# A change to a kernel

A Trainium2 kernel in raw Bass. Each change is traced through the code before it is run; then its result is given, and at the end why.

## The inputs

From the reference program:

~~~python
kernel_name = 'mk_perceiver_d2_seqx_r2_9aad09'
~~~

The reference program's inputs, by name, type and shape:

~~~text
x: float32 [16, 64, 512]
ctx_512: float32 [16, 1601, 256]
L0_xattn_Wq: float32 [512, 512]
L0_xattn_bq: float32 [512]
L0_xattn_Wk: float32 [256, 512]
L0_xattn_bk: float32 [512]
L0_xattn_Wv: float32 [256, 512]
L0_xattn_bv: float32 [512]
L0_xattn_Wo: float32 [512, 512]
L0_xattn_bo: float32 [512]
L0_attn_W_logA: float32 [16, 1, 32]
L0_attn_b_logA: float32 [16, 1]
L0_attn_W_XBC: float32 [16, 160, 32]
L0_attn_b_XBC: float32 [16, 160]
L0_attn_W_gate: float32 [16, 32, 32]
L0_attn_b_gate: float32 [16, 32]
L0_attn_W_out: float32 [512, 512]
L0_attn_b_out: float32 [512]
L0_ffn_router_w: float32 [16, 512]
L0_ffn_router_b: float32 [16]
L0_ffn_w1: float32 [2048, 512]
L0_ffn_b1: float32 [2048]
L0_ffn_w2: float32 [512, 2048]
L0_ffn_b2: float32 [512]
L1_xattn_Wq: float32 [512, 512]
L1_xattn_bq: float32 [512]
L1_xattn_Wk: float32 [256, 512]
L1_xattn_bk: float32 [512]
L1_xattn_Wv: float32 [256, 512]
L1_xattn_bv: float32 [512]
L1_attn_Wq: float32 [512, 64]
L1_attn_Wk: float32 [512, 64]
L1_attn_Wv: float32 [512, 512]
L1_ffn_w_gate: float32 [1536, 512]
L1_ffn_w_up: float32 [1536, 512]
L1_ffn_w_down: float32 [512, 1536]
~~~

## The kernel

This version passes the check below. Parts that the changes do not touch are left out, as marked.

~~~python
from contextlib import ExitStack
import numpy as np
import concourse.bass as bass
from concourse import mybir
F32 = mybir.dt.float32
BF16 = mybir.dt.bfloat16
ALU = mybir.AluOpType
ACT = mybir.ActivationFunctionType
AX = mybir.AxisListType.X
P = 128
B, L, D = 16, 64, 512
TOK = B * L
NT = TOK // P
KD = D // P
NK, CD = 1601, 256
KC = CD // P
# ... lines 17 to 29 left out
WKW = (2 * NROW - 1) * ROWS
# ... lines 31 to 33 left out
ROUND = 12582912.0
# ... lines 35 to 37 left out
class Kit:
    def __init__(self, nc, d, out):
        self.nc, self.d, self.out = nc, d, out
        self.used = []
        self.stats = None
        self.scratch = {n: nc.dram_tensor(f"parts_{n}", (P, 2, WCOLS), BF16, kind="Internal").ap()
                        for n in Dequant.MATRICES}
    def sb(self, ctx, name, shape, dt=F32):
        return ctx.enter_context(self.nc.sbuf_tensor(name, shape, dt))
    def ps(self, ctx, name, shape, dt=F32):
        return ctx.enter_context(self.nc.psum_tensor(name, shape, dt))
    def sem(self, ctx, name):
        self.used.append(self.nc.alloc_semaphore(name=name))
        return self.used[-1]
# ... lines 52 to 63 left out
    def __init__(self, k, ctx, name, x, ident, banks, xT, loaded=None, xhat=None, split=None):
        self.split = split
        self.x, self.ident, self.banks, self.xT = x, ident, banks, xT
        self.loaded = loaded
        self.stats = k.sb(ctx, name + "_stats", [P, NT, 6]) if loaded else k.stats
        self.meanvar = k.sb(ctx, name + "_meanvar", [P, NT, 2])
        self.rstd = k.sb(ctx, name + "_rstd", [P, NT, 1])
        self.xhat = k.sb(ctx, name + "_xhat", [P, NT, D]) if xhat is None else xhat
        self.s_stats = k.sem(ctx, name + "_stats_done")
        self.small = k.sb(ctx, name + "_small", [P, 4, NT])
        self.s_var = k.sem(ctx, name + "_var_done")
        self.s_root = k.sem(ctx, name + "_root_done")
        self.s_hat = k.sem(ctx, name + "_xhat_done")
        self.s_low = k.sem(ctx, name + "_low_done")
        self.s_turned = k.sem(ctx, name + "_turned")
        self.s_xT = k.sem(ctx, name + "_xT_done")
    def on_vector(self, dve):
        before = NT if self.loaded else 0
# ... lines 82 to 123 left out
    def low_on_vector(self, dve):
        for t in range(NT):
            c = slice(t * P, (t + 1) * P)
            dve.wait_ge(self.s_xT, t + 1)
            dve.tensor_tensor(self.split[1][:, :, c], self.xT[:, :, c], self.split[0][:, :, c],
                              ALU.subtract).then_inc(self.s_low, 1)
# ... lines 130 to 134 left out
        block = ctx.enter_context(nc.Block())
# ... lines 136 to 154 left out
def cross0_queries(k, ident, qT, wk, wv, bk):
    nc, d = k.nc, k.d
    with ExitStack() as ctx:
# ... lines 158 to 164 left out
        banks = [k.ps(ctx, f"q0_bank{n}", [P, 512]) for n in range(4)]
# ... lines 166 to 172 left out
        s_hi = k.sem(ctx, "q0_hi_done")
        s_lo = k.sem(ctx, "q0_lo_done")
        norm = Norm(k, ctx, "q0", x, ident, banks[0:2], xT,
                    lambda t: (s_x, 16) if t < NT // 2 else (s_x2, 16))
        block = ctx.enter_context(nc.Block())
        xv = d["x"].rearrange("(t p) n -> p t n", p=P)
        groups = [(m, c) for m in range(KD) for c in range(TOK // 512)]
        @block.sync
        def _(sp):
            sp.dma_start(x[:, 0:NT // 2, :], xv[:, 0:NT // 2, :]).then_inc(s_x, 16)
            sp.dma_start(x[:, NT // 2:NT, :], xv[:, NT // 2:NT, :]).then_inc(s_x2, 16)
            sp.dma_start(wq[:], d["L0_xattn_Wq"].rearrange("(j p) n -> p j n", p=P)).then_inc(s_w, 16)
            sp.dma_start(bq[:], d["L0_xattn_bq"]).then_inc(s_w, 16)
            sp.dma_start(wkf[:], d["L0_xattn_Wk"].rearrange("(j p) n -> p j n", p=P)).then_inc(s_wkv, 16)
            sp.dma_start(wvf[:], d["L0_xattn_Wv"].rearrange("(j p) n -> p j n", p=P)).then_inc(s_wkv, 16)
            sp.dma_start(bk[:], d["L0_xattn_bk"]).then_inc(s_wkv, 16)
            sp.wait_ge(s_wkv, 48)
        @block.vector
        def _(dve):
# ... lines 192 to 198 left out
            for n, (m, c) in enumerate(groups):
# ... lines 200 to 203 left out
                src = qf[:, n % 2, :].rearrange("p (b q) -> p b q", q=L)
# ... lines 205 to 209 left out
        def _(act):
            norm.on_scalar(nc, act)
        @block.tensor
        def _(pe):
            norm.on_tensor(pe)
            pe.wait_ge(s_w, 32)
            pe.wait_ge(norm.s_xT, NT)
            for n, (m, c) in enumerate(groups):
                if n >= 2:
                    pe.wait_ge(s_qf, n - 1)
                for j in range(KD):
                    last = pe.matmul(banks[2 + n % 2][:], wq[:, j, m * P:(m + 1) * P],
                                     xT[:, j, 512 * c:512 * c + 512], start=(j == 0), stop=(j == KD - 1))
                last.then_inc(s_q, 1)
# ... lines 224 to 230 left out
RING = 3
EXP_AFTER = 2
def batch_plan(project, first):
    slots = []
    for p in range(NPAIR):
        proj = list(range(*SLICES[p])) if project else []
        turn = not (p == 0 and first)
# ... lines 238 to 241 left out
        steps += [("pv", 0)] if turn else []
        steps += [("proj", n) for n in proj[3:]]
        steps += [("turn", 3), ("pv", 1)] if turn else []
        if p == 1 and not first:
            steps += [("out", 0)]
        slots.append(steps)
    return slots
def last_plan():
    return [[("late", 2), ("late", 3), ("turn", 0), ("turn", 1), ("turn", 2), ("pv", 0), ("turn", 3), ("pv", 1)],
# ... lines 251 to 256 left out
PLAN_LAST = last_plan()
# ... lines 258 to 264 stand in the diff
        chi = k.sb(ctx, "x0_ctx_hi", [P, KC, NKP], BF16)
# ... lines 266 to 268 left out
        v = k.sb(ctx, "x0_v", [P, 2, 2, len(PTILES), D], BF16)
# ... lines 270 to 292 left out
        exp_done = k.sem(ctx, "x0_exp_done")
# ... lines 294 to 299 stand in the diff
            do(0, 0, PLAN_FIRST, NPROJ)
# ... lines 301 to 305 left out
        def _(sp):
            def load_chunk(b, c, ready):
# ... lines 308 to 310 left out
                src = ctxT[:, b, :, n0:n0 + n] if isinstance(b, int) else \
                    ctxT[:, bass.ds(b, 1), :, n0:n0 + n].rearrange("p a j n -> p (a j) n")
                sp.dma_start(stage[:, c % 2, :, 0:n], src).then_inc(ctx_in[c % 2], 16)
            def load_queries(b, par, free):
                if free is not None:
                    sp.wait_ge(s_done, free)
                for a in range(4):
                    src = qT[32 * a:32 * a + 32, b] if isinstance(b, int) else \
                        qT[32 * a:32 * a + 32, bass.ds(b, 1)].rearrange("p a h m q -> p (a h) m q")
                    for r in range(4):
                        sp.dma_start(qp[32 * r:32 * r + 32, par, a], src).then_inc(qp_in[par], 16)
# ... lines 322 to 330 left out
            load_chunk(1, 2, 5)
# ... lines 332 to 337 stand in the diff
                    load_queries(b + 1, u % 2, 8 * b)
# ... lines 339 to 342 left out
            for b in (B - 3, B - 2):
                load_queries(b + 1, (b + 1) % 2, 8 * b)
                load_chunk(b + 1, 2, 4 * b + 5)
                load_chunk(b + 1, 3, 4 * b + 6)
# ... lines 347 to 352 stand in the diff
                for e in steps:
# ... lines 354 to 359 left out
        def _(pool):
# ... lines 361 to 365 left out
            def low_part(b, c):
                n = QUARTERS[c][1]
                at = slice(QW * c, QW * c + n)
                pool.wait_ge(chi_done, 4 * b + c + 1)
                pool.tensor_tensor(clo[:, :, at], stage[:, c % 2, :, 0:n], chi[:, :, at],
                                   ALU.subtract).then_inc(clo_done, 1)
# ... lines 372 to 387 left out
        def by_vector(plan, r):
            slot = next(p for p, e, r_ in ring_events(plan) if r_ == r)
            groups = [r_ for p, e, r_ in ring_events(plan) if p == slot and r_ is not None]
# ... lines 391 to 401 left out
        def _(pe):
# ... lines 403 to 407 left out
            def project(n, b_next, par, r, base):
# ... lines 409 to 412 left out
                bank = ring[r % RING]
# ... lines 414 to 547 left out
        def _(dve):
# ... lines 549 to 577 left out
            def batch(b, par, plan, base):
                for p, steps in enumerate(plan):
# ... lines 580 to 583 left out
                    for p_, e, r in ring_events(plan):
# ... lines 585 to 590 left out
                        elif e[0] == "turn":
# ... lines 592 to 597 left out
                            dve.tensor_tensor(pT[0:kw, 1, e[1], 0:n], ring[r % RING][0:kw, 0:n], pT[0:kw, 0, e[1], 0:n],
                                              ALU.subtract).then_inc(ring_free, 1)
                        elif e[0] == "out":
                            dve.wait_ge(hi_done, base + (r + 1))
                            tok = bass.ds(L * (b - 1), L) if not isinstance(b, int) else slice(L * (b - 1), L * b)
                            dve.tensor_tensor(catT[:, :, :, tok], ot[:].rearrange("p (a h q) -> p a h q", a=2, h=2),
                                              bvT[:].rearrange("p (a h) -> p a h", a=2).unsqueeze(3).broadcast_to([P, 2, 2, L]),
                                              ALU.add).then_inc(ring_free, 1)
                        elif e == ("pv", 0):
# ... lines 607 to 620 left out
                    project_lo(n, 0, n, n + 1)
# ... lines 622 to 653 stand in the diff
                for i in range(4):
# ... lines 655 to 673 stand in the diff
            for t in range(NT):
                dve.wait_ge(s_x, t + 1)
# ... lines 676 to 682 stand in the diff
    with ExitStack() as ctx:
# ... lines 684 to 689 left out
        wO = k.sb(ctx, "m_wO", [P, KD, D])
# ... lines 691 to 693 left out
        bX = k.sb(ctx, "m_bX", [P, D])
        bA = k.sb(ctx, "m_bA", [P, H])
        bO = k.sb(ctx, "m_bO", [P, D])
        part_rows = slice(0, 64 + H)
# ... lines 698 to 715 left out
        banks = [k.ps(ctx, f"m_bank{n}", [P, 512]) for n in range(8)]
# ... lines 717 to 736 left out
        s_y = k.sem(ctx, "m_y_full")
# ... lines 738 to 740 left out
        s_out = k.sem(ctx, "m_out")
        norm = Norm(k, ctx, "m", x, ident, banks[0:2], xT)
        yg = norm.xhat[:].rearrange("p t n -> p (t n)").rearrange("p (g n) -> p g n", g=KD)
        block = ctx.enter_context(nc.Block())
# ... lines 745 to 747 left out
        def _(pool):
            for w in (wB, wC, wX, wG, wA):
                pool.memset(w[:], 0.0).then_inc(s_zero, 1)
            pool.memset(la3[:], 0.0).then_inc(s_zero, 1)
            pool.memset(sel, 0.0).then_inc(s_zero, 1)
            pool.wait_ge(s_zero, 7)
            for n in range(3):
                if n:
                    pool.wait_ge(s_sel, n)
                pool.affine_select(out=sel, in_=sel, compare_op=ALU.not_equal, fill=1.0, base=-32 * n,
                                   pattern=[[-1, H], [0, P]], channel_multiplier=1).then_inc(s_sel, 1)
        @block.sync
        def _(sp):
            for dst, n in ((bB, "L0_attn_bB"), (bC, "L0_attn_bC"), (bG, "L0_attn_bG")):
                sp.dma_start(dst[:], d[n]).then_inc(s_b, 16)
            for dst, n in ((bX, "L0_attn_bX"), (bA, "L0_attn_bA"), (bO, "L0_attn_bO")):
                sp.dma_start(dst[:], d[n].partition_broadcast(P)).then_inc(s_b, 16)
            sp.dma_start(wO[:], d["L0_attn_W_out"].rearrange("(g p) n -> p g n", p=P)).then_inc(s_b, 16)
            sp.wait_ge(s_zero, 5)
            for a in range(4):
                r = slice(32 * a, 32 * a + 32)
                c = slice(NS * (a % 2), NS * (a % 2) + NS)
                sp.dma_start(wB[r, a // 2::2, c], d["L0_attn_WB"][:, a::4, :]).then_inc(s_w, 16)
                sp.dma_start(wC[r, a // 2::2, c], d["L0_attn_WC"][:, a::4, :]).then_inc(s_w, 16)
                sp.dma_start(wX[r, :, r], d["L0_attn_WX"][:, a::4, :]).then_inc(s_w, 16)
                sp.dma_start(wG[r, :, r], d["L0_attn_WG"][:, a::4, :]).then_inc(s_w, 16)
                sp.dma_start(wA[r, a::H + 4], d["L0_attn_WA"][:, a::4], allow_slow_non_contiguous=True).then_inc(s_w, 16)
            sp.wait_ge(s_w, 16 * 20)
            sp.wait_ge(s_b, 16 * 7)
# ... lines 777 to 939 left out
class Split:
    WIDTH = 2048
    def __init__(self, k, ctx, name, pieces):
        self.nc, self.pieces = k.nc, pieces
        self.stage = k.sb(ctx, name + "_stage", [P, 2, self.WIDTH])
        self.s_in = [k.sem(ctx, f"{name}_in{n}") for n in range(2)]
        self.s_hi = k.sem(ctx, name + "_hi_done")
        self.s_lo = k.sem(ctx, name + "_lo_done")
# ... lines 948 to 950 left out
    def on_sync(self, sp):
        for n, (src, _, _) in enumerate(self.pieces):
            if n >= 2:
                sp.wait_ge(self.s_lo, n - 1)
            sp.dma_start(self.view(n), src).then_inc(self.s_in[n % 2], 16)
    def high_on_scalar(self, act, which):
        for n in which:
            act.wait_ge(self.s_in[n % 2], 16 * (n // 2 + 1))
            self.nc.scalar.copy(self.pieces[n][1], self.view(n)).then_inc(self.s_hi, 1)
    def low_on_gpsimd(self, pool):
        for n, (_, hi, lo) in enumerate(self.pieces):
# ... lines 962 to 964 left out
NB, BW = 16, 128
TOPK = NB // 4
def block_ffn(k, ident, x):
    nc, d = k.nc, k.d
    F = NB * BW
    with ExitStack() as ctx:
# ... lines 971 to 980 left out
        b2 = k.sb(ctx, "f_b2", [P, D])
# ... lines 982 to 992 left out
        banks = [k.ps(ctx, f"f_bank{n}", [P, 512]) for n in range(8)]
        pieces = [(d["L0_ffn_w1"].rearrange("(j p) n -> p j n", p=P)[:, j:j + 1, :], w1[:, 0, j:j + 1, :],
                   w1[:, 1, j:j + 1, :]) for j in range(KD)]
# ... lines 996 to 1001 stand in the diff
        s_r = k.sem(ctx, "f_router_full")
# ... lines 1003 to 1011 left out
        s_y = k.sem(ctx, "f_y_full")
        s_xo = k.sem(ctx, "f_x_bias")
        s_out = k.sem(ctx, "f_out")
        norm = Norm(k, ctx, "f", x, ident, banks[0:2], xT, xhat=xhat, split=(xs[:, 0], xs[:, 1]))
        block = ctx.enter_context(nc.Block())
        groups = [(blk, c) for blk in range(NB) for c in range(2)]
        @block.sync
        def _(sp):
            sp.dma_start(rw[:], d["L0_ffn_router_w"].rearrange("(j p) n -> p j n", p=P)).then_inc(s_in, 16)
            sp.dma_start(rb[:], d["L0_ffn_router_b"].partition_broadcast(P)).then_inc(s_in, 16)
# ... lines 1022 to 1027 stand in the diff
            pool.memset(sel[:], 0.0).then_inc(s_set, 1)
            pool.memset(lower[:], 1.0).then_inc(s_set, 1)
            pool.wait_ge(s_set, 2)
            pool.affine_select(out=sel[:], in_=sel[:], compare_op=ALU.not_equal, fill=1.0, base=0,
                               pattern=[[-1, NB], [0, P]], channel_multiplier=1).then_inc(s_sel, 1)
            pool.affine_select(out=lower[:], in_=lower[:], compare_op=ALU.is_ge, fill=0.0, base=-1,
                               pattern=[[1, NB], [-1, NB]], channel_multiplier=0).then_inc(s_sel, 1)
            split.low_on_gpsimd(pool)
            for n, (blk, c) in enumerate(groups):
# ... lines 1037 to 1042 stand in the diff
            pe.wait_ge(s_in, 64)
            for t in range(NT):
# ... lines 1045 to 1049 left out
            def hidden(n):
                blk, c = groups[n]
                if n >= 3:
                    pe.wait_ge(s_relu, n - 2)
                for i, (hw, hx) in enumerate(TERMS):
# ... lines 1055 to 1065 left out
            pe.wait_ge(split.s_lo, KD)
# ... lines 1067 to 1076 left out
                if n < 2:
                    masks(n)
# ... lines 1079 to 1084 stand in the diff
            for t in range(NT):
                if t >= 2:
                    pe.wait_ge(s_out, t - 1)
                for i, (hh, hw) in enumerate(TERMS):
# ... lines 1089 to 1095 stand in the diff
                blk, c = groups[n]
                act.wait_ge(s_masked, n + 1)
                nc.scalar.copy(h[:, 0, blk, 512 * c:512 * c + 512], masked[:, n % 2, :]).then_inc(s_hhi, 1)
            norm.on_scalar(nc, act)
            split.high_on_scalar(act, range(0, 2))
            act.wait_ge(s_v, 3)
            nc.scalar.activation(prob[:], logit[:], ACT.Exp).then_inc(s_e, 1)
            split.high_on_scalar(act, range(2, KD + 4))
            act.wait_ge(s_in, 64)
            for n, (blk, c) in enumerate(groups):
                act.wait_ge(s_h, n + 1)
                if n >= 2:
                    act.wait_ge(s_masked, n - 1)
                nc.scalar.activation(act_out[:, n % 2, :], banks[3 + n % 3][:], ACT.Relu,
# ... lines 1110 to 1116 stand in the diff
            norm.low_on_vector(dve)
            dve.wait_ge(s_in, 64)
            dve.wait_ge(s_r, 1)
            dve.tensor_tensor(logit[:], banks[2][:, 0:NT * NB].rearrange("p (t n) -> p t n", t=NT),
                              rb[:].unsqueeze(1).broadcast_to([P, NT, NB]), ALU.add).then_inc(s_v, 1)
            dve.wait_ge(s_v, 1)
            dve.tensor_reduce(stat[:, 0, :], logit[:], AX, ALU.max).then_inc(s_v, 1)
            dve.wait_ge(s_v, 2)
            dve.tensor_tensor(logit[:], logit[:], stat[:, 0, :].unsqueeze(2).broadcast_to([P, NT, NB]),
                              ALU.subtract).then_inc(s_v, 1)
            dve.wait_ge(s_e, 1)
            dve.tensor_reduce(stat[:, 1, :], prob[:], AX, ALU.add).then_inc(s_v, 1)
# ... lines 1129 to 1131 left out
            dve.tensor_tensor(prob[:], prob[:], stat[:, 2, :].unsqueeze(2).broadcast_to([P, NT, NB]),
# ... lines 1133 to 1135 left out
            for t in range(NT):
# ... lines 1137 to 1145 left out
                dve.tensor_tensor(beats[:, 0], beats[:, 0], beats[:, 1], ALU.add).then_inc(s_v, 1)
                dve.wait_ge(s_v, 6 + 6 * t + 4)
                dve.tensor_reduce(rank[:, t, :], beats[:, 0], AX, ALU.add).then_inc(s_v, 1)
# ... lines 1149 to 1153 left out
            for t in range(NT):
                dve.tensor_tensor(x[:, t, :], x[:, t, :], b2[:], ALU.add).then_inc(s_xo, 1)
            for n, (blk, c) in enumerate(groups):
                dve.wait_ge(s_relu, n + 1)
                dve.wait_ge(s_mt, n + 2)
                if n >= 2:
# ... lines 1160 to 1170 stand in the diff
        qk = k.sb(ctx, "y_qk", [P, NT, KC, P])
# ... lines 1172 to 1176 left out
def cross1_queries(k, ident, x, qk, cq, cT, cT_in):
    nc, d = k.nc, k.d
    with ExitStack() as ctx:
        xT = k.sb(ctx, "yq_xT", [P, KD, TOK])
        qT = k.sb(ctx, "yq_qT", [P, KD, TOK])
        wq = k.sb(ctx, "yq_wq", [P, KD, D])
        wkT = k.sb(ctx, "yq_wkT", [P, KD, CD])
        bq = k.sb(ctx, "yq_bq", [P, KD])
        bk = k.sb(ctx, "yq_bk", [P, KD])
        bv = k.sb(ctx, "yq_bv", [P, D])
        banks = [k.ps(ctx, f"yq_bank{n}", [P, 512]) for n in range(8)]
        wide = [banks[n] for n in (2, 3, 5)]
        s_in = k.sem(ctx, "yq_in")
# ... lines 1190 to 1192 left out
        s_qk = k.sem(ctx, "yq_qk_done")
# ... lines 1194 to 1200 stand in the diff
        @block.sync
        def _(sp):
            sp.dma_start(wq[:], d["L1_xattn_Wq"].rearrange("(j p) n -> p j n", p=P)).then_inc(s_in, 16)
            sp.dma_start(wkT[:], d["L1_xattn_WkT"].rearrange("(j p) n -> p j n", p=P)).then_inc(s_in, 16)
# ... lines 1205 to 1220 stand in the diff
            pe.wait_ge(s_in, 80)
            pe.wait_ge(norm.s_xT, NT)
            for n, (m, c) in enumerate(groups):
# ... lines 1224 to 1230 left out
            for c in range(2):
                for j in range(KD):
                    last = pe.matmul(banks[4 + c][0:1, :], bk[:, j:j + 1], qT[:, j, 512 * c:512 * c + 512],
                                     start=(j == 0), stop=(j == KD - 1))
                last.then_inc(s_c, 1)
            for n, (m, c) in enumerate(kgroups):
                if n >= 2:
                    pe.wait_ge(s_qk, n - 1)
                for j in range(KD):
# ... lines 1240 to 1268 stand in the diff
            for n, (m, c) in enumerate(kgroups):
# ... lines 1270 to 1277 stand in the diff
    FULL = NK // P
    with ExitStack() as ctx:
# ... lines 1280 to 1286 left out
        wv = k.sb(ctx, "y_wv", [P, KC, D])
# ... lines 1288 to 1305 left out
        s_wo = k.sem(ctx, "y_wout_full")
        s_x = k.sem(ctx, "y_x_done")
        block = ctx.enter_context(nc.Block())
# ... lines 1309 to 1311 left out
        def _(sp):
            def load(u, par, ready):
# ... lines 1314 to 1318 left out
                for s in () if one else range(2):
                    src = ctxT[:, bass.ds(2 * u + s, 1)].rearrange("p a j n -> p (a j) n")
# ... lines 1321 to 1325 left out
                for s in range(2):
                    src = ctxN[:, 2 * u + s] if one else \
# ... lines 1328 to 1370 left out
                    def turn(j):
                        t = (other + j) % 2
                        if j >= 2 or not (isinstance(u, int) and u == 1):
                            pe.wait_ge(s_tf, 5 * (u - 1) + j - 1)
                        for i, (k0, kw) in enumerate(TGROUPS[j]):
                            last = pe.transpose(tb[t][0:kw, P * i:P * i + P], prob[:, other, k0:k0 + kw], ident[:])
                        last.then_inc(s_t, 1)
# ... lines 1378 to 1459 left out
def self1(k, ident, low, x):
    nc, d = k.nc, k.d
    with ExitStack() as ctx:
        xT = k.sb(ctx, "s_xT", [P, KD, TOK])
        wq = k.sb(ctx, "s_wq", [P, 2, KD, DQ])
        wv = k.sb(ctx, "s_wv", [P, KD, D])
# ... lines 1466 to 1471 left out
        banks = [k.ps(ctx, f"s_bank{n}", [P, 512]) for n in range(8)]
        s_in = k.sem(ctx, "s_in")
# ... lines 1474 to 1484 left out
        s_r = k.sem(ctx, "s_inv_done")
# ... lines 1486 to 1504 stand in the diff
            pe.wait_ge(s_in, 48)
# ... lines 1506 to 1511 left out
            def values(t):
                if t >= 2:
                    pe.wait_ge(s_vc, t - 1)
                for j in range(KD):
                    last = pe.matmul(banks[t % 2][:], xT[:, j, t * P:(t + 1) * P], wv[:, j, :],
# ... lines 1517 to 1521 left out
            for t in range(NT):
                tile = slice(t * P, (t + 1) * P)
                last = pe.matmul(banks[6 + t // 4][:, P * (t % 4):P * (t % 4) + P], qkT[:, 0, tile], qkT[:, 1, tile],
                                 start=True, stop=True)
            last.then_inc(s_s, 1)
# ... lines 1527 to 1533 stand in the diff
                last = pe.transpose(banks[6 + t // 4][:, P * (t % 4):P * (t % 4) + P], prob[:, t, :], ident[:])
# ... lines 1535 to 1542 left out
        def _(act):
            norm.on_scalar(nc, act)
            for t in range(NT):
                act.wait_ge(s_v, t + 1)
                nc.scalar.copy(v[:, t, :], banks[t % 2][:]).then_inc(s_vc, 1)
            act.wait_ge(s_b, 1)
# ... lines 1549 to 1565 stand in the diff
                                  ALU.add).then_inc(s_sc, 1)
            dve.wait_ge(s_sc, NT)
# ... lines 1568 to 1574 stand in the diff
                                banks[6 + n][:].rearrange("p (t q) -> p t q", q=P)).then_inc(s_tc, 1)
# ... lines 1576 to 1578 left out
            for t in range(NT):
                dve.wait_ge(s_o, t + 1)
                dve.scalar_tensor_tensor(x[:, t, :], banks[2 + t % 4][:], stat[:, 3, t:t + 1], x[:, t, :],
                                         ALU.mult, ALU.add).then_inc(s_x, 1)
                k.tile_stats(dve, x, t, (s_x, t + 1))
NF = 1536
MF = NF // P
QB = 32
# ... lines 1587 to 1667 stand in the diff
        up = k.sb(ctx, "g_up", [P, MF, TOK])
        gate = k.sb(ctx, "g_gate", [P, MF, TOK])
        early = up[:].rearrange("p m n -> p (m n)")
        xhat = early[:, 0:NT * D].rearrange("p (t n) -> p t n", t=NT)
        uT = early[:, NT * D:2 * NT * D].rearrange("p (j n) -> p j n", j=KD)
        xs = k.sb(ctx, "g_x_split", [P, 2, KD, TOK], BF16)
        wug = k.sb(ctx, "g_w", [P, 2, 2, WCOLS], BF16)
        osplit = wug[:].rearrange("p a b n -> p (a b n)").rearrange("p (h m n) -> p h m n", h=2, m=MF)
        wd = k.sb(ctx, "g_wd", [P, 2, MF, D], BF16)
# ... lines 1677 to 1683 left out
        banks = [k.ps(ctx, f"g_bank{n}", [P, 512]) for n in range(8)]
# ... lines 1685 to 1691 left out
        s_unit = k.sem(ctx, "g_unit")
# ... lines 1693 to 1712 left out
        s_y = k.sem(ctx, "g_y_full")
# ... lines 1714 to 1716 left out
        block = ctx.enter_context(nc.Block())
        groups = [(w, m, c) for w in (1, 0) for m in range(MF) for c in range(2)]
# ... lines 1719 to 1723 left out
        def _(sp):
            for n in (1, 0):
                sp.dma_start(wug[:, n], k.scratch[Dequant.MATRICES[n]]).then_inc(s_w[n], 16)
            sp.wait_ge(s_gs, MF)
            sp.dma_start(wd[:].rearrange("p h m n -> p h (m n)"), k.scratch[Dequant.MATRICES[2]]).then_inc(s_w[2], 16)
            out = k.out.rearrange("(t p) n -> p t n", p=P)
            for t in range(NT):
                sp.wait_ge(s_x, t + 1)
                sp.dma_start(out[:, t, :], x[:, t, :]).then_inc(s_st, 16)
            sp.wait_ge(s_st, 16 * NT)
# ... lines 1734 to 1833 left out
        def _(dve):
# ... lines 1835 to 1861 left out
            for m in range(MF + 2):
# ... lines 1863 to 1873 left out
                if m >= 4:
                    i = m - 4
                    dve.wait_ge(s_gs, i + 1)
                    dve.tensor_reduce(amax[:, 3, i:i + 1], gate[:, i, :], AX, ALU.max,
                                      apply_absolute_value=True).then_inc(s_am2, 1)
            dve.wait_ge(s_am, len(groups))
            scale_of(2, amax[:, 2, :], 5, 1.0)
            for i in range(MF - 2, MF):
                dve.wait_ge(s_gs, i + 1)
                dve.tensor_reduce(amax[:, 3, i:i + 1], gate[:, i, :], AX, ALU.max,
                                  apply_absolute_value=True).then_inc(s_am2, 1)
# ... lines 1885 to 1894 left out
            for m in range(MF + 3):
# ... lines 1896 to 1898 left out
                if m - 1 in by_vector:
# ... lines 1900 to 1905 left out
                    dve.tensor_reduce(amax[:, 4, i:i + 1], gate[:, i, :], AX, ALU.max,
                                      apply_absolute_value=True).then_inc(s_am3, 1)
                if m - 3 in by_gpsimd:
                    dve.wait_ge(s_hp, by_gpsimd.index(m - 3) + 1)
                    dve.tensor_reduce(amax[:, 4, m - 3:m - 2], gate[:, m - 3, :], AX, ALU.max,
                                      apply_absolute_value=True).then_inc(s_am3, 1)
# ... lines 1912 to 1919 left out
            dve.wait_ge(s_unit, 12)
            dve.reciprocal(unit[:, 4, 2:3], unit[:, 4, 0:1]).then_inc(s_unit, 1)
            dve.wait_ge(s_unit, 13)
            dve.tensor_tensor(unit[:, 4, 1:2], unit[:, 4, 2:3], unit[:, 3, 3:4], ALU.mult).then_inc(s_unit, 1)
            for m in range(MF):
                dve.wait_ge(s_o1, m + 1)
                dve.tensor_scalar(osplit[:, 0, m, :], gate[:, m, :], ROUND, None, ALU.subtract).then_inc(s_oh, 1)
                dve.wait_ge(s_oh, m + 1)
                dve.scalar_tensor_tensor(osplit[:, 1, m, :], gate[:, m, :], ROUND, osplit[:, 0, m, :],
                                         ALU.subtract, ALU.subtract).then_inc(s_ol, 1)
            for t in range(NT):
                dve.wait_ge(s_y, t + 1)
                dve.scalar_tensor_tensor(x[:, t, :], banks[t][:], unit[:, 4, 0:1], x[:, t, :], ALU.mult,
                                         ALU.add).then_inc(s_x, 1)
def cross0(k, ident, x):
    d = k.d
    with ExitStack() as c0:
        catT = k.sb(c0, "catT", [P, 2, 2, TOK])
        bvT = k.sb(c0, "bvT", [P, 4])
        qT = x[:].rearrange("p t n -> p (t n)").bitcast(BF16).rearrange("p (b h m q) -> p b h m q", b=B, h=2, m=KD)
        wk = k.sb(c0, "wk_split", [P, 2, KC, KD * WKW], BF16)
        wv = k.sb(c0, "wv_split", [P, 2, KC, D], BF16)
# ... lines 1942 to 1949 stand in the diff
        ident = k.sb(ctx, "ident", [P, P])
        tri = k.sb(ctx, "tri", [P, P])
        low = k.sb(ctx, "low", [P, P])
        constants(k, ident, tri, low)
        x = k.sb(ctx, "x", [P, NT, D])
# ... lines 1955 to 1960 left out
        self1(k, ident, low, x)
        quant_ffn(k, ident, x)
def load_small(k, pairs):
    nc = k.nc
    with ExitStack() as ctx:
        s = k.sem(ctx, "small_in")
        block = ctx.enter_context(nc.Block())
        @block.sync
        def _(sp):
            for dst, src in pairs:
                sp.dma_start(dst[:], src).then_inc(s, 16)
            sp.wait_ge(s, 16 * len(pairs))
# ... lines 1973 to 1977 left out
    ctx = i["ctx_512"]
# ... lines 1979 to 2021 left out
~~~

## The check

Each version is built for the chip and then run in the instruction-level simulator with its race detector on. The run must end, and the outputs must be finite and agree with the reference within bounds. A version can fail by a data race, a semaphore race, a deadlock, NaN or inf, wrong values, a read of memory that it has not written, or a refusal by the build. The simulator fills memory that was never written with NaN and refuses most reads of bytes that still belong to an earlier tile.

## Change 1, to the kernel above

~~~diff
--- before.py
+++ after.py
@@ -258,7 +258,7 @@
 N_FIRST, N_MID, N_END = ring_uses(PLAN_FIRST), ring_uses(PLAN_MID), ring_uses(PLAN_END)
 def ring_base(b):
     return NPROJ + N_FIRST - N_MID + b * N_MID
-def cross0_batches(k, ident, qT, wk, wv, bk, catT, bvT):
+def cross0_batches(k, ident, qT, wk, wv, bk, catT, bvT, wo):
     nc, d = k.nc, k.d
     with ExitStack() as ctx:
         stage = k.sb(ctx, "x0_stage", [P, 2, KC, QW])
@@ -294,6 +294,7 @@
         pv_done = k.sem(ctx, "x0_pv_done")
         inv_done = k.sem(ctx, "x0_inv_done")
         o_done = k.sem(ctx, "x0_o_done")
+        wo_in = k.sem(ctx, "x0_wo_in")
         block = ctx.enter_context(nc.Block())
         ctxT = d["ctxT"].rearrange("b (j p) n -> p b j n", p=P)
         def each_batch(eng, do, last=None):
@@ -332,6 +333,7 @@
             load_chunk(1, 3, 6)
             load_chunk(2, 0, 7)
             load_chunk(2, 1, 8)
+            sp.dma_start(wo[:], d["L0_xattn_Wo"].rearrange("t p n -> p t n")).then_inc(wo_in, 16)
             with sp.Fori(0, (B - 4) // 2) as i:
                 for u in range(2):
                     b = 2 * i + 1 + u
@@ -347,6 +349,7 @@
                 load_chunk(min(b + 2, B - 1), 0, 4 * b + 7)
                 if b + 2 < B:
                     load_chunk(b + 2, 1, 4 * b + 8)
+            sp.wait_ge(wo_in, 16)
         def ring_events(plan):
             r = 0
             for p, steps in enumerate(plan):
@@ -622,32 +625,24 @@
             each_batch(dve, batch)
 def load_x_again(k, sp, x, s_in):
     sp.dma_start(x[:], k.d["x"].rearrange("(t p) n -> p t n", p=P)).then_inc(s_in, 16)
-def cross0_output(k, ident, x, catT):
+def cross0_output(k, x, catT, wo):
     nc, d = k.nc, k.d
-    NB_O = 6
+    NB_O = 8
     with ExitStack() as ctx:
-        wo = k.sb(ctx, "o0_wo", [P, 4, D])
         bo = k.sb(ctx, "o0_bo", [P, D])
         banks = [k.ps(ctx, f"o0_bank{n}", [P, 512]) for n in range(8)]
         s_in = k.sem(ctx, "o0_in")
-        s_wo = k.sem(ctx, "o0_wo_in")
         s_x = k.sem(ctx, "o0_x")
         s_sum = k.sem(ctx, "o0_sum")
         s_out = k.sem(ctx, "o0_out")
-        dq = Dequant(k, ctx, 0, banks[NB_O:], ident)
         block = ctx.enter_context(nc.Block())
         @block.sync
         def _(sp):
-            sp.dma_start(wo[:], d["L0_xattn_Wo"].rearrange("t p n -> p t n")).then_inc(s_wo, 16)
-            dq.load(sp)
             load_x_again(k, sp, x, s_in)
             sp.dma_start(bo[:], d["L0_xattn_bo"].partition_broadcast(P)).then_inc(s_in, 16)
-            sp.wait_ge(s_wo, 16)
             sp.wait_ge(s_in, 32)
-            dq.store(sp)
         @block.tensor
         def _(pe):
-            pe.wait_ge(s_wo, 16)
             for t in range(NT):
                 if t >= NB_O:
                     pe.wait_ge(s_out, t - NB_O + 1)
@@ -655,19 +650,8 @@
                     last = pe.matmul(banks[t % NB_O][:], catT[:, i // 2, i % 2, t * P:(t + 1) * P], wo[:, i, :],
                                      start=(i == 0), stop=(i == 3))
                 last.then_inc(s_sum, 1)
-            dq.turn(pe, range(MF))
-        @block.gpsimd
-        def _(pool):
-            dq.multiply(pool)
-        @block.scalar
-        def _(act):
-            dq.high(act, range(MF))
         @block.vector
         def _(dve):
-            dq.scales(dve)
-            dq.divide(dve)
-            dq.round(dve)
-            dq.unshift(dve)
             dve.wait_ge(s_in, 32)
             for t in range(NT):
                 dve.tensor_tensor(x[:, t, :], x[:, t, :], bo[:], ALU.add).then_inc(s_x, 1)
@@ -676,7 +660,6 @@
                 dve.wait_ge(s_sum, t + 1)
                 dve.tensor_tensor(x[:, t, :], x[:, t, :], banks[t % NB_O][:], ALU.add).then_inc(s_out, 1)
                 k.tile_stats(dve, x, t, (s_out, t + 1))
-            dq.low(dve, range(MF))
 NS = 64
 def state_space(k, ident, tri, x):
     nc, d = k.nc, k.d
@@ -996,6 +979,7 @@
         pieces += [(d["L0_ffn_w2"].rearrange("(j p) n -> p j n", p=P)[:, j:j + 4, :], w2[:, 0, j:j + 4, :],
                     w2[:, 1, j:j + 4, :]) for j in range(0, NB, 4)]
         split = Split(k, ctx, "f_split", pieces)
+        dq = Dequant(k, ctx, split.stage, (split.s_lo, len(pieces)), banks[2], ident)
         s_in = k.sem(ctx, "f_in")
         s_set = k.sem(ctx, "f_set")
         s_sel = k.sem(ctx, "f_sel_done")
@@ -1022,6 +1006,7 @@
             sp.dma_start(b1[:], d["L0_ffn_b1"]).then_inc(s_in, 16)
             sp.dma_start(b2[:], d["L0_ffn_b2"].partition_broadcast(P)).then_inc(s_in, 16)
             split.on_sync(sp)
+            dq.on_sync(sp)
             sp.wait_ge(s_in, 64)
         @block.gpsimd
         def _(pool):
@@ -1037,6 +1022,10 @@
                 pool.wait_ge(s_hhi, n + 1)
                 pool.tensor_tensor(h[:, 1, blk, 512 * c:512 * c + 512], masked[:, n % 2, :],
                                    h[:, 0, blk, 512 * c:512 * c + 512], ALU.subtract).then_inc(s_hlo, 1)
+                for i in dq.fronts(n):
+                    dq.multiply_on_gpsimd(pool, i)
+            for i in range(dq.EARLY, dq.count):
+                dq.multiply_on_gpsimd(pool, i)
         @block.tensor
         def _(pe):
             norm.on_tensor(pe)
@@ -1079,6 +1068,8 @@
             for n in range(3, len(groups)):
                 masks(n - 1)
                 hidden(n)
+                for i in dq.turns(n):
+                    dq.turn_on_tensor(pe, i)
             masks(len(groups) - 1)
             pe.wait_ge(split.s_lo, KD + 4)
             pe.wait_ge(s_hlo, len(groups))
@@ -1089,7 +1080,10 @@
                     for j in range(NB):
                         last = pe.matmul(banks[t % 2][:], h[:, hh, j, t * P:(t + 1) * P], w2[:, hw, j, :],
                                          start=(i == 0 and j == 0), stop=(i == 2 and j == NB - 1))
-                last.then_inc(s_y, 1)
+                    if i == 2:
+                        last.then_inc(s_y, 1)
+                    for p in dq.turns(len(groups) + 3 * t + i):
+                        dq.turn_on_tensor(pe, p)
         @block.scalar
         def _(act):
             def high(n):
@@ -1110,7 +1104,12 @@
                                      bias=b1[:, blk:blk + 1]).then_inc(s_relu, 1)
                 if n >= 1:
                     high(n - 1)
+                for i in dq.turns(n - 1):
+                    dq.high_on_scalar(act, i)
             high(len(groups) - 1)
+            for i in range(dq.count):
+                if dq.turn_at(i) >= len(groups) - 1:
+                    dq.high_on_scalar(act, i)
         @block.vector
         def _(dve):
             norm.on_vector(dve)
@@ -1160,11 +1159,22 @@
                     dve.wait_ge(s_hlo, n - 1)
                 dve.tensor_tensor(masked[:, n % 2, :], act_out[:, n % 2, :], banks[6 + n % 2][:],
                                   ALU.mult).then_inc(s_masked, 1)
+                for i in dq.turns(n - 1):
+                    dq.low_on_vector(dve, i)
+                for i in dq.fronts(n):
+                    dq.front_on_vector(dve, i)
             dve.wait_ge(s_xo, NT)
             for t in range(NT):
+                for slot in range(len(groups) + 3 * t, len(groups) + 3 * t + 3):
+                    for i in dq.turns(slot - 1):
+                        dq.low_on_vector(dve, i)
+                    for i in dq.fronts(slot):
+                        dq.front_on_vector(dve, i)
                 dve.wait_ge(s_y, t + 1)
                 dve.tensor_tensor(x[:, t, :], x[:, t, :], banks[t % 2][:], ALU.add).then_inc(s_out, 1)
                 k.tile_stats(dve, x, t, (s_out, t + 1))
+            for i in dq.turns(len(groups) + 3 * NT - 1):
+                dq.low_on_vector(dve, i)
 def cross1(k, ident, x):
     nc, d = k.nc, k.d
     with ExitStack() as ctx:
@@ -1194,7 +1204,6 @@
         s_c = k.sem(ctx, "yq_cq_full")
         s_x = k.sem(ctx, "yq_x_done")
         norm = Norm(k, ctx, "yq", x, ident, banks[0:2], xT)
-        dq = Dequant(k, ctx, 1, banks[6:8], ident)
         block = ctx.enter_context(nc.Block())
         groups = [(m, c) for c in range(2) for m in range(KD)]
         kgroups = [(m, c) for c in range(2) for m in range(KC)]
@@ -1205,16 +1214,11 @@
             sp.dma_start(bq[:], d["L1_xattn_bq"]).then_inc(s_in, 16)
             sp.dma_start(bk[:], d["L1_xattn_bk"]).then_inc(s_in, 16)
             sp.dma_start(bv[:], d["L1_xattn_bv"].partition_broadcast(P)).then_inc(s_in, 16)
-            dq.load(sp)
             ctxT = d["ctxT"].rearrange("b (j p) n -> p b j n", p=P)
             for u in range(2):
                 for s in range(2):
                     sp.dma_start(cT[:, u, s], ctxT[:, 2 * u + s]).then_inc(cT_in[u], 16)
             sp.wait_ge(s_in, 80)
-            dq.store(sp)
-        @block.gpsimd
-        def _(pool):
-            dq.multiply(pool)
         @block.tensor
         def _(pe):
             norm.on_tensor(pe)
@@ -1240,29 +1244,19 @@
                     last = pe.matmul(banks[n % 2][:], wkT[:, j, m * P:(m + 1) * P],
                                      qT[:, j, 512 * c:512 * c + 512], start=(j == 0), stop=(j == KD - 1))
                 last.then_inc(s_k, 1)
-                if n >= 2:
-                    dq.turn(pe, range(MF // 2 * (n - 2), MF // 2 * (n - 1)))
         @block.scalar
         def _(act):
             norm.on_scalar(nc, act)
-            dq.high(act, range(MF))
         @block.vector
         def _(dve):
             norm.on_vector(dve)
             dve.wait_ge(s_in, 80)
             for t in range(NT):
                 dve.tensor_tensor(x[:, t, :], x[:, t, :], bv[:], ALU.add).then_inc(s_x, 1)
-            dq.scales(dve)
             for n, (m, c) in enumerate(groups):
                 dve.wait_ge(s_q, n + 1)
                 dve.tensor_scalar(qT[:, m, 512 * c:512 * c + 512], wide[n % 3][:], bq[:, m:m + 1], None,
                                   ALU.add).then_inc(s_qT, 1)
-                if n == 1:
-                    dq.divide(dve)
-                elif n == 3:
-                    dq.round(dve)
-                elif n == 4:
-                    dq.unshift(dve)
             for c in range(2):
                 dve.wait_ge(s_c, c + 1)
                 dve.tensor_copy(cq[:, 512 * c:512 * c + 512], banks[4 + c][0:1, :]).then_inc(s_x, 1)
@@ -1270,8 +1264,6 @@
                 dve.wait_ge(s_k, n + 1)
                 dve.tensor_copy(qk[:, 4 * c:4 * c + 4, m, :],
                                 banks[n % 2][:].rearrange("p (t q) -> p t q", q=P)).then_inc(s_qk, 1)
-                if n >= 2:
-                    dq.low(dve, range(MF // 2 * (n - 2), MF // 2 * (n - 1)))
 def cross1_batches(k, ident, x, qk, cq, cT, cT_in):
     nc, d = k.nc, k.d
     NKT = len(KTILES)
@@ -1486,19 +1478,13 @@
         s_o = k.sem(ctx, "s_o_full")
         s_x = k.sem(ctx, "s_x_done")
         norm = Norm(k, ctx, "sn", x, ident, banks[0:2], xT)
-        dq = Dequant(k, ctx, 2, banks[0:2], ident)
         block = ctx.enter_context(nc.Block())
         @block.sync
         def _(sp):
             for n, w in enumerate(("L1_attn_Wq", "L1_attn_Wk")):
                 sp.dma_start(wq[:, n], d[w].rearrange("(j p) n -> p j n", p=P)).then_inc(s_in, 16)
             sp.dma_start(wv[:], d["L1_attn_Wv"].rearrange("(j p) n -> p j n", p=P)).then_inc(s_in, 16)
-            dq.load(sp)
             sp.wait_ge(s_in, 48)
-            dq.store(sp)
-        @block.gpsimd
-        def _(pool):
-            dq.multiply(pool)
         @block.tensor
         def _(pe):
             norm.on_tensor(pe)
@@ -1527,7 +1513,6 @@
             for t in range(2, NT):
                 values(t)
             pe.wait_ge(s_vc, NT)
-            dq.turn(pe, range(MF))
             pe.wait_ge(s_sc, NT)
             for t in range(NT):
                 pe.wait_ge(s_e, t + 1)
@@ -1549,17 +1534,12 @@
             for t in range(NT):
                 nc.scalar.activation(prob[:, t, :], sc[:, t, :], ACT.Exp, bias=stat[:, 1, t:t + 1],
                                      scale=float(DQ) ** -0.5, accum_out=stat[:, 2, t:t + 1]).then_inc(s_e, 1)
-            dq.high(act, range(MF))
         @block.vector
         def _(dve):
             norm.on_vector(dve)
-            dq.scales(dve)
-            dq.divide(dve)
             for n in range(4):
                 dve.wait_ge(s_q, n + 1)
                 dve.tensor_copy(qkT[:, n // 2, 512 * (n % 2):512 * (n % 2) + 512], banks[2 + n][0:DQ, :]).then_inc(s_qc, 1)
-            dq.round(dve)
-            dq.unshift(dve)
             dve.wait_ge(s_s, 1)
             for t in range(NT):
                 dve.tensor_tensor(sc[:, t, :], banks[6 + t // 4][:, P * (t % 4):P * (t % 4) + P], low[:],
@@ -1568,7 +1548,6 @@
             dve.tensor_reduce(stat[:, 0, :], sc[:], AX, ALU.max).then_inc(s_m, 1)
             dve.wait_ge(s_m, 1)
             dve.tensor_scalar(stat[:, 1, :], stat[:, 0, :], -float(DQ) ** -0.5, None, ALU.mult).then_inc(s_b, 1)
-            dq.low(dve, range(MF))
             for n in range(2):
                 dve.wait_ge(s_t, n + 1)
                 dve.tensor_copy(pT[:, 4 * n:4 * n + 4, :],
@@ -1587,81 +1566,93 @@
 WCOLS = NF * D // P
 class Dequant:
     MATRICES = ("L1_ffn_w_up", "L1_ffn_w_gate", "L1_ffn_w_down")
-    def __init__(self, k, ctx, n, banks, ident):
-        self.k, self.nc, self.banks, self.ident = k, k.nc, banks, ident
-        self.name = self.MATRICES[n]
-        self.w = k.sb(ctx, f"w{n}_w", [P, WCOLS])
-        self.scale = k.sb(ctx, f"w{n}_scale", [P, 2, WCOLS // QB])
-        self.parts = k.sb(ctx, f"w{n}_parts", [P, 2, WCOLS], BF16)
-        self.s_in = k.sem(ctx, f"w{n}_in")
-        self.s_unit = k.sem(ctx, f"w{n}_units")
-        self.s_back = k.sem(ctx, f"w{n}_scaled")
-        self.s_turn = k.sem(ctx, f"w{n}_turned")
-        self.s_hi = k.sem(ctx, f"w{n}_high")
-        self.s_lo = k.sem(ctx, f"w{n}_low")
-        self.s_out = k.sem(ctx, f"w{n}_out")
-        if n < 2:
-            w = self.w[:].rearrange("p (o j c) -> p o j c", o=MF, j=KD)
-            self.groups = [([w[:, 4 * og + i, j, :] for i in range(4)],
-                            slice(j * NF + 512 * og, j * NF + 512 * og + 512))
-                           for j in range(KD) for og in range(MF // 4)]
-        else:
-            w = self.w[:].rearrange("p (o j c) -> p o j c", o=KD, j=MF)
-            self.groups = [([w[:, i, j, :] for i in range(4)], slice(512 * j, 512 * j + 512)) for j in range(MF)]
-    def load(self, sp):
-        src = self.k.d[self.name].rearrange("(o p) c -> p o c", p=P)
-        sp.dma_start(self.w[:].rearrange("p (o c) -> p o c", o=src.shape[1]), src).then_inc(self.s_in, 16)
-    def store(self, sp):
-        step = 3
-        for g in range(0, len(self.groups), step):
-            sp.wait_ge(self.s_lo, g + step)
-            c = slice(512 * g, 512 * (g + step))
-            sp.dma_start(self.k.scratch[self.name][:, :, c], self.parts[:, :, c]).then_inc(self.s_out, 16)
-        sp.wait_ge(self.s_out, 16 * (len(self.groups) // step))
-    def scales(self, dve):
-        s, inv = self.scale[:, 0], self.scale[:, 1]
-        dve.wait_ge(self.s_in, 16)
-        dve.tensor_reduce(s, self.w[:].rearrange("p (b i) -> p b i", i=QB), AX, ALU.max,
-                          apply_absolute_value=True).then_inc(self.s_unit, 1)
-        dve.wait_ge(self.s_unit, 1)
+    SLOTS, PARTS = 4, 3
+    EARLY = 14
+    FIRST = 4
+    def __init__(self, k, ctx, stage, free, bank, ident):
+        self.k, self.nc, self.bank, self.ident, self.free = k, k.nc, bank, ident, free
+        self.w = stage[:].rearrange("p a n -> p (a n)").rearrange("p (s n) -> p s n", n=512)
+        self.scale = k.sb(ctx, "w_scale", [P, self.SLOTS, 2, 512 // QB])
+        self.parts = k.sb(ctx, "w_parts", [P, self.PARTS, 2, 512], BF16)
+        self.s_in = [k.sem(ctx, f"w_in{n}") for n in range(self.SLOTS)]
+        self.s_unit = k.sem(ctx, "w_units")
+        self.s_back = k.sem(ctx, "w_scaled")
+        self.s_turn = k.sem(ctx, "w_turned")
+        self.s_hi = k.sem(ctx, "w_high")
+        self.s_lo = k.sem(ctx, "w_low")
+        self.s_out = [k.sem(ctx, f"w_out{n}") for n in range(self.PARTS)]
+        self.pieces = []
+        for n, name in enumerate(self.MATRICES):
+            src = k.d[name].rearrange("(o p) c -> p o c", p=P)
+            for a in range(MF):
+                j, og = (a // (MF // 4), a % (MF // 4)) if n < 2 else (a, 0)
+                c0 = (j * NF if n < 2 else 512 * j) + 512 * og
+                self.pieces.append((src[:, 4 * og:4 * og + 4, P * j:P * j + P], k.scratch[name][:, :, c0:c0 + 512]))
+        self.count = len(self.pieces)
+    def front_at(self, i):
+        return self.FIRST + 2 * i if i < self.EARLY else 32 + i - self.EARLY
+    def turn_at(self, i):
+        return min(self.front_at(i) + 4, 33) if i < self.EARLY else self.front_at(i) + 1
+    def fronts(self, slot):
+        return [i for i in range(self.count) if self.front_at(i) == slot]
+    def turns(self, slot):
+        return [i for i in range(self.count) if self.turn_at(i) == slot]
+    def on_sync(self, sp):
+        def load(i):
+            if i >= self.SLOTS:
+                sp.wait_ge(self.s_turn, i - self.SLOTS + 1)
+            sp.dma_start(self.w[:, i % self.SLOTS, :].rearrange("p (o c) -> p o c", o=4),
+                         self.pieces[i][0]).then_inc(self.s_in[i % self.SLOTS], 16)
+        sp.wait_ge(*self.free)
+        for i in range(self.SLOTS):
+            load(i)
+        for i in range(self.count):
+            if i + self.SLOTS < self.count:
+                load(i + self.SLOTS)
+            sp.wait_ge(self.s_lo, i + 1)
+            sp.dma_start(self.pieces[i][1], self.parts[:, i % self.PARTS]).then_inc(self.s_out[i % self.PARTS], 16)
+        for n in range(self.PARTS):
+            sp.wait_ge(self.s_out[n], 16 * (self.count // self.PARTS))
+    def front_on_vector(self, dve, i):
+        w = self.w[:, i % self.SLOTS, :]
+        blocks = w.rearrange("p (b n) -> p b n", n=QB)
+        s, inv = self.scale[:, i % self.SLOTS, 0], self.scale[:, i % self.SLOTS, 1]
+        dve.wait_ge(self.s_in[i % self.SLOTS], 16 * (i // self.SLOTS + 1))
+        if i >= self.SLOTS:
+            dve.wait_ge(self.s_back, i - self.SLOTS + 1)
+        dve.tensor_reduce(s, blocks, AX, ALU.max, apply_absolute_value=True).then_inc(self.s_unit, 1)
+        dve.wait_ge(self.s_unit, 6 * i + 1)
         dve.tensor_scalar(s, s, 1.0 / 7.0, 1e-12, ALU.mult, ALU.max).then_inc(self.s_unit, 1)
-        dve.wait_ge(self.s_unit, 2)
+        dve.wait_ge(self.s_unit, 6 * i + 2)
         dve.reciprocal(inv, s).then_inc(self.s_unit, 1)
-    def divide(self, dve):
-        w = self.w[:].rearrange("p (b i) -> p b i", i=QB)
-        dve.wait_ge(self.s_unit, 3)
-        dve.tensor_tensor(w, w, self.scale[:, 1].unsqueeze(2).broadcast_to([P, WCOLS // QB, QB]),
+        dve.wait_ge(self.s_unit, 6 * i + 3)
+        dve.tensor_tensor(blocks, blocks, inv.unsqueeze(2).broadcast_to([P, 512 // QB, QB]),
                           ALU.mult).then_inc(self.s_unit, 1)
-    def round(self, dve):
-        dve.wait_ge(self.s_unit, 4)
-        dve.tensor_scalar(self.w[:], self.w[:], ROUND, None, ALU.add).then_inc(self.s_unit, 1)
-    def unshift(self, dve):
-        dve.wait_ge(self.s_unit, 5)
-        dve.tensor_scalar(self.w[:], self.w[:], ROUND, 7.0, ALU.subtract, ALU.min).then_inc(self.s_unit, 1)
-    def multiply(self, pool):
-        w = self.w[:].rearrange("p (b i) -> p b i", i=QB)
-        pool.wait_ge(self.s_unit, 6)
-        pool.tensor_tensor(w, w, self.scale[:, 0].unsqueeze(2).broadcast_to([P, WCOLS // QB, QB]),
+        dve.wait_ge(self.s_unit, 6 * i + 4)
+        dve.tensor_scalar(w, w, ROUND, None, ALU.add).then_inc(self.s_unit, 1)
+        dve.wait_ge(self.s_unit, 6 * i + 5)
+        dve.tensor_scalar(w, w, ROUND, 7.0, ALU.subtract, ALU.min).then_inc(self.s_unit, 1)
+    def multiply_on_gpsimd(self, pool, i):
+        blocks = self.w[:, i % self.SLOTS, :].rearrange("p (b n) -> p b n", n=QB)
+        pool.wait_ge(self.s_unit, 6 * i + 6)
+        pool.tensor_tensor(blocks, blocks, self.scale[:, i % self.SLOTS, 0].unsqueeze(2).broadcast_to([P, 512 // QB, QB]),
                            ALU.mult).then_inc(self.s_back, 1)
-    def turn(self, pe, which):
-        for g in which:
-            if g == 0:
-                pe.wait_ge(self.s_back, 1)
-            if g >= 2:
-                pe.wait_ge(self.s_lo, g - 1)
-            for a, block in enumerate(self.groups[g][0]):
-                last = pe.transpose(self.banks[g % 2][:, P * a:P * a + P], block, self.ident[:])
-            last.then_inc(self.s_turn, 1)
-    def high(self, act, which):
-        for g in which:
-            act.wait_ge(self.s_turn, g + 1)
-            self.nc.scalar.copy(self.parts[:, 0, self.groups[g][1]], self.banks[g % 2][:]).then_inc(self.s_hi, 1)
-    def low(self, dve, which):
-        for g in which:
-            dst = self.groups[g][1]
-            dve.wait_ge(self.s_hi, g + 1)
-            dve.tensor_tensor(self.parts[:, 1, dst], self.banks[g % 2][:], self.parts[:, 0, dst],
-                              ALU.subtract).then_inc(self.s_lo, 1)
+    def turn_on_tensor(self, pe, i):
+        pe.wait_ge(self.s_back, i + 1)
+        if i:
+            pe.wait_ge(self.s_lo, i)
+        for a in range(4):
+            last = pe.transpose(self.bank[:, P * a:P * a + P], self.w[:, i % self.SLOTS, P * a:P * a + P], self.ident[:])
+        last.then_inc(self.s_turn, 1)
+    def high_on_scalar(self, act, i):
+        act.wait_ge(self.s_turn, i + 1)
+        if i >= self.PARTS:
+            act.wait_ge(self.s_out[i % self.PARTS], 16 * (i // self.PARTS))
+        self.nc.scalar.copy(self.parts[:, i % self.PARTS, 0, :], self.bank[:]).then_inc(self.s_hi, 1)
+    def low_on_vector(self, dve, i):
+        dve.wait_ge(self.s_hi, i + 1)
+        dve.tensor_tensor(self.parts[:, i % self.PARTS, 1, :], self.bank[:], self.parts[:, i % self.PARTS, 0, :],
+                          ALU.subtract).then_inc(self.s_lo, 1)
 def quant_ffn(k, ident, x):
     nc, d = k.nc, k.d
     with ExitStack() as ctx:
@@ -1942,8 +1933,9 @@
         bk = k.sb(c0, "bk", [P, NROW * KD])
         load_small(k, [(bvT, d["L0_xattn_bv"])])
         cross0_queries(k, ident, qT, wk, wv, bk)
-        cross0_batches(k, ident, qT, wk, wv, bk, catT, bvT)
-        cross0_output(k, ident, x, catT)
+        wo = k.sb(c0, "wo", [P, 4, D])
+        cross0_batches(k, ident, qT, wk, wv, bk, catT, bvT, wo)
+        cross0_output(k, x, catT, wo)
 def build(nc, d, out):
     k = Kit(nc, d, out)
     with ExitStack() as ctx:
~~~

### Trace

1. The hunks in order.
 - `cross0_batches`: takes `wo`, adds semaphore `wo_in`, one DMA into `wo` before the `Fori`, and a closing `sp.wait_ge(wo_in, 16)`.
 - `cross0_output`: own `wo`, `s_wo` and Dequant removed; `NB_O` 6 to 8.
 - `block_ffn`: a Dequant over `split.stage` and `banks[2]`, with calls on SP, Pool, PE, ACT, DVE.
 - `cross1_queries`, `self1`: Dequant removed.
 - `Dequant`: rewritten as 36 pieces, 4 slots, 3 part buffers.
 - `cross0`: allocates `wo` after the queries.

2. `wo`. The DMA fills all of [P, 4, 512], SP waits for 16 before its block ends, and the first reader is the matmul of the next block. `load_small` hands `bvT` over in this manner. Stale bytes from the query phase are wholly overwritten. It adds 8 KiB during the batches; that total lies in left-out lines.

3. `cross0_output`. With 8 banks and NT = 8, `if t >= NB_O` never fires and each bank is written once. DVE waits `s_sum` t+1 before reading bank t. `x` still waits on `s_in` 32, which SP feeds with two DMAs. The removed `s_wo` wait is replaced by step 2.

4. Does the new piece order cover the same data? For n < 2 the source is [1536, 512], a gives j = a // 3 and og = a % 3, with c0 = j·1536 + 512·og: a = 0 gives 0, a = 4 gives 2048, a = 11 gives 5632. For n = 2, c0 = 512·a, up to 5632. Both tile 6144 = WCOLS and match the old groups. Each piece is [128, 4, 128]; blocks of 32 along c stay whole, so the scales are the old ones. Reduce of [P, 16, 32] gives [P, 16], the shape of `scale[:, slot, 0]`. Arithmetic is unchanged.

5. The schedule. `front_at`: i = 0 at 4, 13 at 30, 14 at 32, 35 at 53. `turn_at`: i = 0 at 8, 11 at 30, 12 at 32, 13 and 14 at 33, 15 at 34, 35 at 54.
 - PE: slots 3 to 31 take i = 0..11; 32 to 55 take 12..35.
 - ACT: `turns(n - 1)`, n up to 31, takes 0..11; the tail takes `turn_at >= 31`, 12..35.
 - DVE: fronts 0..13 in the loop, 14..35 in the tail; lows 0..11 in the loop, then 12 at slot 33, 13 and 14 at slot 34, up to 35 at slot 55.
 - Pool: 0..13 in the loop, 14..35 after.
 Every engine does each piece once, in rising order, so the cumulative counts are meaningful.

6. Can the main loop cycle? Take n = 12, with turn 2 on PE. It needs `s_back` 3, Pool's multiply 2 at slot 8, fed by DVE front 2 at slot 8; and `s_lo` 2, low 1 at DVE slot 11. DVE slot 11 needs `s_mt` 13; if masks(11) supplies that, it is issued at PE slot 12 before the turn, as printed by `masks(n - 1)`. Low 1 needs high 1 on ACT at n = 11, after high(10), which needs `s_masked` 11 from DVE slot 10. Low 2 sits at DVE slot 13, after `masked` 13 is issued. Pool's multiply follows `low` n, and that needs `s_hhi` n+1 from ACT n+1, never a later PE slot than the turn. No edge runs backwards.

7. Can the tail cycle? PE slot 32: matmuls, then turn 12 needing `s_lo` 12 (low 11, DVE slot 31). Slot 33: turn 13 needs low 12 (DVE slot 33); DVE does front 14 first, whose load needs turn 10, already past. Turn 14, also at slot 33, needs low 13 at DVE slot 34; that low needs only turn 13 and ACT. Low 14 follows turn 14. Front 16 needs load 16, hence turn 12. Then `s_y` 1 comes from slot 34, before turn 15. For slot 50, front 32 needs load 32 and turn 28, at PE slot 47. PE t waits `s_out` t-1, given by DVE iteration t-2, whose pieces need PE slots no later than 32 + 3(t-2) + 1, plus its `s_y`. All resolves.

8. Does SP block it? Iteration i issues load i+4 after `s_turn` i+1, then waits `s_lo` i+1. Load 16 comes in iteration 12, after `s_lo` 12; load 32 in iteration 28, after `s_lo` 28. Front 32 comes at DVE slot 50, low 27 at slot 47. No stall for ever. `split.s_lo` 8 needs Pool's Split pass, which precedes its group loop, and all Split loads are already issued; pieces number KD + 4 = 8.

9. Stage reuse. `stage` is 2·2048 fp32, seen as eight 512-wide slots, four used. SP's wait on the eighth Split low puts ACT's and Pool's readers of the staging behind it, as far as the left-out `low_on_gpsimd` waits on `s_hi`. Load i+4 waits for transpose i; that transpose waited for Pool, which waited for DVE's sixth step. Closed for w.

10. Semaphore sharing. `w_in` slot 0 carries loads 0, 4, 8; load 4 is issued after turn 1, behind DVE's wait for 16, so two are never in flight against the count the Trainium skill's DMA page warns about. `w_out` 0 carries stores 0, 3; store 3 follows high 3, which waited for 16. The end wait is 16·12 = 192 each. `s_unit` is raised by DVE only: six per front, wait 6i+1 after the reduce, up to 6i+5; Pool 6i+6.

11. Scale and parts. Front 4 overwrites scale slot 0 after `s_back` 1, Pool's last read of it. DVE's own reads were waited at 6i+3 and 6i+4. High 3 overwrites parts 0 after store 0; low 3 inherits this through `s_hi`.

12. Bank 2. Can a transpose meet another access there? Turn i waits `s_lo` i, so low i-1 has read, and low waited for high. ACT and DVE reads are ordered by `s_hi`. The first turn waits `s_back` 1, behind front 0 on DVE, well after the `s_v` 1 logit read was waited. Hidden banks are 3..5, masks 6, 7, y 0, 1. A y group stays open over a transpose, but in another bank; the PSUM page of the Trainium skill makes the clearing per bank, so its partial sum stands.

13. Legality. Pool touches `w` and `scale`, both SBUF. Low has one PSUM input. The transpose is fp32 into fp32 PSUM. DMAs do not cast.

14. Removed blocks. In `self1` PE keeps `s_vc` NT and `s_sc` NT; in `cross1_queries` banks 6 and 7 lose their user only. Neither's printed lines wait on a removed semaphore. `quant_ffn` reads scratch after SP's `s_out` waits end the `block_ffn` block.

15. Space in `block_ffn`: 512 B of scale plus 6 KiB of parts, against removed allocations in other phases; its total cannot be formed.

16. Weighing. No fault was found. The riskiest new access is the transpose into `banks[2]` amid the FFN, closed by `pe.wait_ge(self.s_lo, i)` and the `s_back` wait. What remains is space in left-out lines of two phases. The forecast is a pass.

Verdict before the run: it passes the check (chance of passing: 83 in 100).

### Result

The version passed the check. It also gave the right result on a Trainium2 chip.

## Why change 1 passed

A near version deadlocked:

~~~text
DeadlockException: Deadlock detected!
simulate(): machine quiescent with 53 timeline(s) still parked — deadlock:
  core 0 I-22365: parked on SemWait { wait: SyncWait { sync_type: semaphore, id: 183, ant_name: Some("w_turned"), wait_mode: sem_ge_imm, wait_value: Some(14), wait_reg: None }, receive_overhead_ns: 0 }
  core 0 I-22574: parked on SemWait { wait: SyncWait { sync_type: semaphore, id: 181, ant_name: Some("w_units"), wait_mode: sem_ge_imm, wait_value: Some(102), wait_reg: None }, receive_overhead_ns: 35 }
[cut]
~~~

From that version to this one:

~~~diff
--- before.py
+++ after.py
@@ -1593,5 +1593,5 @@
         return self.FIRST + 2 * i if i < self.EARLY else 32 + i - self.EARLY
     def turn_at(self, i):
-        return self.front_at(i) + (4 if i < self.EARLY else 1)
+        return min(self.front_at(i) + 4, 33) if i < self.EARLY else self.front_at(i) + 1
     def fronts(self, slot):
         return [i for i in range(self.count) if self.front_at(i) == slot]
~~~

The likeliest break was the order of transposes where the two halves of the schedule meet. The rule comes from the code: `s_turn`, `s_lo` and `s_hi` are cumulative counts, and a wait for i or i + 1 assumes pieces 0 to i are handled in rising order on every engine.

Here `min(self.front_at(i) + 4, 33)` puts piece 13 at slot 33 beside piece 14, and `turns` lists 13 first.

In the near version piece 13 lands at 30 + 4 = 34 and piece 14 at 32 + 1 = 33. PE would take 14 first and stop at `pe.wait_ge(self.s_lo, i)` for 14. DVE can reach only 13, from lows 0 to 12. `s_turn` stays at 13, because PE cannot reach turn 13.

The message fits: `w_turned` 14 is ACT's high 13 or SP's load 17 (it does not say which), and `w_units` 102 = 6·16 + 6 is Pool's multiply 16. DVE's front 16 stands behind low 14 in slot 34, and low 14 needs `s_hi` 15, which ACT cannot give. PE's own wait is not among the printed lines, so its place is likely, deduced from the code.

The passing version ran correctly in the simulator and gave the right result on the chip.

The trace in hindsight. The forecast was right. Steps 5 and 7 decided it: "13 and 14 at 33" and "Turn 14, also at slot 33, needs low 13" follow exactly the order that the near version lost.

One false step: step 10, "load 4 is issued after turn 1". The wait is `s_turn` 4 - 4 + 1 = 1, met by turn 0 in the trace's own numbering; its conclusion about one load in flight stands.

Left-out lines carried part of steps 6 (`masks`), 9 (`low_on_gpsimd`), and 2 and 15 (space). The pass settles the doubt about space and about a stall; the chip's correct result is reported separately.

To carry over. When a pipeline's pieces are placed by two schedule formulas and its waits are cumulative counts, list the pieces around the joint and check that every engine takes them in the same rising order.
